# A change to a kernel

A Trainium2 kernel in raw Bass. Each change is traced through the code before it is run; then its result is given, and at the end why.

## The reference

~~~python
import numpy as np
import jax
import jax.numpy as jnp
def _softmax(x, axis=-1):
    return jax.nn.softmax(x, axis=axis)
def _gelu(x):
    return jax.nn.gelu(x, approximate=True)
def _silu(x):
    return jax.nn.silu(x)
def _sigmoid(x):
    return jax.nn.sigmoid(x)
def _layernorm(x, axis=-1, eps=1e-5):
    m = jnp.mean(x, axis=axis, keepdims=True)
    v = jnp.var(x, axis=axis, keepdims=True)
    return (x - m) / jnp.sqrt(v + eps)
def _scatter_add(tgt, idx, src, axis=0):
    return tgt.at[idx].add(src)
def _segment_sum(src, seg, n):
    return jax.ops.segment_sum(src, seg, n)
kernel_name = 'mk_metaformer_d1_conv_nhwc128_d1a0ff'
def setup_inputs(seed: int = 0):
    np.random.seed(seed)
    _w = jnp.asarray
    def _rec_inputs():
        import jax
        import jax.numpy as jnp
        _gk = jax.random.key(seed)
        x = -0.0002091 + 1 * jax.random.normal(jax.random.fold_in(_gk, 1), (16, 112, 112, 128), jnp.float32)
        return x
    x = _rec_inputs()
    def _L0_conv_setup():
        import jax, jax.numpy as jnp
        import numpy as np
        WS = 7
        NH = 8
        C = 128
        HS = C // NH
        def _rel_index(ws):
            coords = np.stack(np.meshgrid(np.arange(ws), np.arange(ws), indexing='ij'), 0).reshape(2, -1)
            rel = coords[:, :, None] - coords[:, None, :] + (ws - 1)
            return jnp.asarray(rel[0] * (2 * ws - 1) + rel[1])
        key = jax.random.key(seed)
        ks = jax.random.split(key, 6)
        B, H, W = (16, 112, 112)
        s = 0.02
        return {'x': jax.random.normal(ks[0], (B, H, W, C), jnp.float32), 'w_q': jax.random.normal(ks[1], (C, C), jnp.float32) * s, 'w_k': jax.random.normal(ks[2], (C, C), jnp.float32) * s, 'w_v': jax.random.normal(ks[3], (C, C), jnp.float32) * s, 'w_o': jax.random.normal(ks[4], (C, C), jnp.float32) * s, 'b_o': jnp.zeros((C,), jnp.float32), 'rel_bias': jax.random.normal(ks[5], ((2 * WS - 1) ** 2, NH), jnp.float32) * s}
    _L0_conv_all = _L0_conv_setup()
    _L0_conv_in = {k: v for k, v in _L0_conv_all.items() if k in ('w_q', 'w_k', 'w_v', 'w_o', 'b_o', 'rel_bias', )}
    del _L0_conv_all
    def _L0_ffn_setup():
        import jax, jax.numpy as jnp
        import numpy as np
        BN_EPS = 1e-05
        key = jax.random.key(seed)
        k1, k2, k3 = jax.random.split(key, 3)
        B, T, I, H = (64, 2048, 128, 128)
        x = jax.random.normal(k1, (B, T, I), dtype=jnp.float32)
        W = jax.random.normal(k2, (H, I), dtype=jnp.float32) * (1.0 / np.sqrt(I))
        V = jnp.linalg.qr(jax.random.normal(k3, (H, H), dtype=jnp.float32))[0]
        gamma = jnp.ones((H,), dtype=jnp.float32)
        beta = jnp.zeros((H,), dtype=jnp.float32)
        return {'x': x, 'W': W, 'V': V, 'gamma': gamma, 'beta': beta}
    _L0_ffn_all = _L0_ffn_setup()
    _L0_ffn_in = {k: v for k, v in _L0_ffn_all.items() if k in ('W', 'V', 'gamma', 'beta', )}
    del _L0_ffn_all
    return {
        "x": x,
        "L0_conv_w_q": _L0_conv_in["w_q"],
        "L0_conv_w_k": _L0_conv_in["w_k"],
        "L0_conv_w_v": _L0_conv_in["w_v"],
        "L0_conv_w_o": _L0_conv_in["w_o"],
        "L0_conv_b_o": _L0_conv_in["b_o"],
        "L0_conv_rel_bias": _L0_conv_in["rel_bias"],
        "L0_ffn_W": _L0_ffn_in["W"],
        "L0_ffn_V": _L0_ffn_in["V"],
        "L0_ffn_gamma": _L0_ffn_in["gamma"],
        "L0_ffn_beta": _L0_ffn_in["beta"],
    }
def reference(x, L0_conv_w_q, L0_conv_w_k, L0_conv_w_v, L0_conv_w_o, L0_conv_b_o, L0_conv_rel_bias, L0_ffn_W, L0_ffn_V, L0_ffn_gamma, L0_ffn_beta):
    import jax
    import jax.numpy as jnp
    def _L0_conv_ref(x, w_q, w_k, w_v, w_o, b_o, rel_bias):
        import jax, jax.numpy as jnp
        import numpy as np
        WS = 7
        NH = 8
        C = 128
        HS = C // NH
        def _rel_index(ws):
            coords = np.stack(np.meshgrid(np.arange(ws), np.arange(ws), indexing='ij'), 0).reshape(2, -1)
            rel = coords[:, :, None] - coords[:, None, :] + (ws - 1)
            return jnp.asarray(rel[0] * (2 * ws - 1) + rel[1])
        B, H, W, Cc = x.shape
        ws = WS
        N = ws * ws
        xw = x.reshape(B, H // ws, ws, W // ws, ws, Cc)
        xw = xw.transpose(0, 1, 3, 2, 4, 5).reshape(-1, N, Cc)
        scale = HS ** (-0.5)
        q = (xw @ w_q).reshape(-1, N, NH, HS).transpose(0, 2, 1, 3) * scale
        k = (xw @ w_k).reshape(-1, N, NH, HS).transpose(0, 2, 1, 3)
        v = (xw @ w_v).reshape(-1, N, NH, HS).transpose(0, 2, 1, 3)
        attn = jnp.einsum('bhnd,bhmd->bhnm', q, k)
        bias = rel_bias[_rel_index(ws)].transpose(2, 0, 1)
        attn = jax.nn.softmax(attn + bias[None], axis=-1)
        o = jnp.einsum('bhnm,bhmd->bhnd', attn, v)
        o = o.transpose(0, 2, 1, 3).reshape(-1, N, Cc)
        o = o @ w_o + b_o
        o = o.reshape(B, H // ws, W // ws, ws, ws, Cc)
        return o.transpose(0, 1, 3, 2, 4, 5).reshape(B, H, W, Cc)
    def _L0_ffn_ref(x, W, V, gamma, beta):
        import jax, jax.numpy as jnp
        import numpy as np
        BN_EPS = 1e-05
        B, T, H = (x.shape[0], x.shape[1], W.shape[0])
        Wx = jnp.einsum('bti,hi->bth', x, W)
        flat = Wx.reshape(B * T, H)
        mean = jnp.mean(flat, axis=0)
        var = jnp.var(flat, axis=0)
        Wx = ((flat - mean) * jax.lax.rsqrt(var + BN_EPS) * gamma + beta).reshape(B, T, H)
        Vt = V.T
        def step(yt, wx_t):
            yt = jax.nn.sigmoid(wx_t + yt @ Vt)
            return (yt, yt)
        y0 = jnp.zeros((B, H), dtype=Wx.dtype)
        _, ys = jax.lax.scan(step, y0, jnp.swapaxes(Wx, 0, 1))
        return jnp.swapaxes(ys, 0, 1)
    def _gn(v, G=32, eps=1e-5):
        B_, H_, W_, C_ = v.shape
        g = v.reshape(B_, H_, W_, G, C_ // G)
        m = jnp.mean(g, axis=(1, 2, 4), keepdims=True)
        s = jnp.var(g, axis=(1, 2, 4), keepdims=True)
        return ((g - m) / jnp.sqrt(s + eps)).reshape(v.shape)
    def _ln_c(v, eps=1e-6):
        m = jnp.mean(v, axis=-1, keepdims=True)
        s = jnp.var(v, axis=-1, keepdims=True)
        return (v - m) / jnp.sqrt(s + eps)
    def _ln_t(v, eps=1e-5):
        m = jnp.mean(v, axis=-1, keepdims=True)
        s = jnp.var(v, axis=-1, keepdims=True)
        return (v - m) / jnp.sqrt(s + eps)
    def _to_tokens(v):
        B_, H_, W_, C_ = v.shape
        return v.reshape(B_, H_ * W_, C_)
    def _from_tokens(t, like):
        return t.reshape(like.shape)
    x = x + _L0_conv_ref(_ln_c(x), L0_conv_w_q, L0_conv_w_k, L0_conv_w_v, L0_conv_w_o, L0_conv_b_o, L0_conv_rel_bias)
    t = _to_tokens(x)
    t = t + _L0_ffn_ref(_ln_t(t), L0_ffn_W, L0_ffn_V, L0_ffn_gamma, L0_ffn_beta)
    x = _from_tokens(t, x)
    return x
_drawn_inputs = setup_inputs
def setup_inputs(seed=0):
    import zlib
    import numpy as np
    out = dict(_drawn_inputs(seed))
    spreads = {'L0_conv_b_o': (0.0, 0.1), 'L0_ffn_gamma': (1.0, 0.556), 'L0_ffn_beta': (0.0, 0.414)}
    factors = {'L0_conv_w_q': 8.0,
     'L0_conv_w_k': 8.0,
     'L0_conv_w_v': 8.0,
     'L0_conv_w_o': 8.0,
     'L0_conv_rel_bias': 8.0}
    for name, (base, spread) in spreads.items():
        noise = np.random.default_rng([zlib.crc32(name.encode()), seed]).standard_normal(out[name].shape)
        drawn = base * np.exp(spread * noise) if base else spread * noise
        out[name] = jnp.asarray(drawn.astype(out[name].dtype))
    for name, factor in factors.items():
        out[name] = (out[name] * factor).astype(out[name].dtype)
    return out
~~~

## The kernel

This version passes the check below. Parts that the changes do not touch are left out, as marked.

~~~python
from contextlib import ExitStack
import concourse.bass as bass
from concourse import mybir
F32 = mybir.dt.float32
BF16 = mybir.dt.bfloat16
I32 = mybir.dt.int32
ALU = mybir.AluOpType
ACT = mybir.ActivationFunctionType
AX_X = mybir.AxisListType.X
C = 128
NH, HS = 8, 16
WS = 7
N = WS * WS
NW = 16
PW = WS * NW
ST = NW * N
HP = NH // 2
# ... lines 18 to 25 stand in the diff
HALF = ST // 2
CS = 4
NG = 4
WARM = 16
LN1_EPS, LN2_EPS, BN_EPS = 1e-6, 1e-5, 1e-5
# ... lines 31 to 40 stand in the diff
    if not (isinstance(value, int) and value <= 0):
        eng.wait_ge(semaphore, value)
def nth(half, par, ahead=0):
    return half + (par + ahead) // 2 + 1
def build(nc, images, x, w_q, w_k, w_v, w_o, b_o, rel_bias, ffn_w, ffn_wT, ffn_vT, gamma, beta, ident, x1_rec, out):
    NS = x.shape[0]
    with ExitStack() as ctx:
        def sb(name, shape, dt=F32):
            return ctx.enter_context(nc.sbuf_tensor(name, shape, dt))
        identity = sb("identity", [128, 128])
# ... lines 51 to 55 left out
def phase_a(nc, NS, x, w_q, w_k, w_v, w_o, b_o, rel_bias, ffn_wT, ident, x1_rec, identity, minus_half, acc1, acc2):
    with ExitStack() as ctx:
        def sb(name, shape, dt=F32):
            return ctx.enter_context(nc.sbuf_tensor(name, shape, dt))
        def sem(name):
            return ctx.enter_context(nc.semaphore(name))
        w_in = {k: sb(f"w{k}_in", [128, C]) for k in "qkvu"}
        center = sb("center", [128, 128])
        wq = sb("wq", [128, C])
        wk = sb("wk", [128, C])
        wv = sb("wv", [128, C])
        wu = sb("wu", [128, C])
# ... lines 68 to 82 stand in the diff
        eps = sb("eps", [PW, 2, WS])
        c32 = sb("c32", [PW, 2, WS])
        st = [sb(f"st{i}", [PW, 2, WS]) for i in range(5)]
        rs = sb("rs", [PW, 2, WS])
        xn = sb("xn", [PW, WS, C])
# ... lines 88 to 113 stand in the diff
        evac = {k: sem(f"{k}_evac") for k in ("xT", "k", "v", "q", "ot", "o", "x2T", "u")}
        s_psum = sem("s_psum")
        biased = sem("biased")
        max_ready = sem("max_ready")
        shifted = sem("shifted")
        t_psum = sem("t_psum")
# ... lines 120 to 122 left out
        on_ready = sem("on_ready")
        bn1_ready = sem("bn1_ready")
        bn2_ready = sem("bn2_ready")
        st_steps = sem("st_steps")
        rs_ready = sem("rs_ready")
        xn_ready = sem("xn_ready")
        acc1_done = sem("acc1_done")
        usq_ready = sem("usq_ready")
# ... lines 131 to 138 stand in the diff
                u -= 2
                if u < 0:
                    u += len(SHARED)
                    back = back - 1
                if isinstance(back, int) and back < -3:
# ... lines 144 to 150 stand in the diff
                body(s // 2, s % 2)
            with eng.Fori(2, NS // 2 - 2) as half:
                body(half, 0)
                body(half, 1)
            for s in range(NS - 4, NS + 3):
                body(s // 2, s % 2)
# ... lines 157 to 171 stand in the diff
                    at_least(sp, xn_ready, s + 2)
                    sp.dma_start(xs[1 - par][:, :, :], at_strip(x, s + 3)).then_inc(x_in[1 - par], 16)
                if exists(s - 1):
                    if exists(s - 3):
                        sp.wait_ge(rec_out[1 - par], 16 * nth(half, par, -3))
# ... lines 177 to 186 stand in the diff
            bodies(sp, body)
            for i in range(2):
                sp.wait_ge(rec_out[i], 16 * (NS // 2))
        @block.gpsimd
        def _(pool):
            nc.gpsimd.memset(bias_runs[:, :, :], 0.0).then_inc(setup, 1)
            nc.gpsimd.memset(minus_half[:, :, :], -0.5).then_inc(setup, 1)
# ... lines 194 to 204 stand in the diff
            def statistics(half, par):
                s = 2 * half + par
                if not (exists(s + 2) or exists(s - 2)):
                    return
                at_least(pool, evac["u"], 2 * (s - 2) if exists(s - 3) else 0)
                if exists(s + 2):
# ... lines 211 to 216 left out
                TT(st[0][:, :, :], halves[:, :, :, 0, 1], halves[:, :, :, 1, 1], ALU.subtract).then_inc(st_steps, 1)
                TT(st[1][:, :, :], halves[:, :, :, 0, 2], halves[:, :, :, 1, 2], ALU.add).then_inc(st_steps, 1)
                pool.wait_ge(st_steps, done + 1)
                TT(st[2][:, :, :], st[0][:, :, :], st[0][:, :, :], ALU.mult).then_inc(st_steps, 1)
                pool.wait_ge(st_steps, done + 2)
                TT(st[3][:, :, :], st[1][:, :, :], eps[:, :, :], ALU.add).then_inc(st_steps, 1)
                pool.wait_ge(st_steps, done + 3)
                TT(st[4][:, :, :], st[2][:, :, :], c32[:, :, :], ALU.mult).then_inc(st_steps, 1)
                pool.wait_ge(st_steps, done + 5)
                TT(st[3][:, :, :], st[3][:, :, :], st[4][:, :, :], ALU.add).then_inc(st_steps, 1)
                pool.wait_ge(st_steps, done + 6)
                TT(rs[:, :, :], st[3][:, :, :], minus_half[0:PW, :, :], ALU.pow).then_inc(rs_ready, 1)
            def body(half, par):
                s = 2 * half + par
                for d in range(DS):
                    if d == 0 and exists(s - 3):
                        pool.wait_ge(evac["u"], 2 * (s - 2))
                        at_least(pool, acc1_done, s - 3)
                        nc.gpsimd.tensor_tensor(acc1[:, :, :], acc1[:, :, :], rec[1 - par][:, :, C:REC],
                                                ALU.add).then_inc(acc1_done, 1)
                    if d == 1 and exists(s - 3):
                        pool.wait_ge(usq_ready, s - 2)
                        at_least(pool, acc2_done, s - 3)
                        nc.gpsimd.tensor_tensor(acc2[:, :, :], acc2[:, :, :], usq[:, :, :],
                                                ALU.add).then_inc(acc2_done, 1)
                    if d == 2:
                        statistics(half, par)
                    if d == 3 and exists(s + 2):
                        pool.wait_ge(rs_ready, s + 3)
                        at_least(pool, psum["xT"], 2 * (s + 2))
                        nc.gpsimd.tensor_tensor(xn[:, :, :], xs[par][:, :, :],
                                                rs[:, 0, :, None].to_broadcast([PW, WS, C]),
# ... lines 249 to 256 stand in the diff
        def _(pe):
            pe.wait_ge(consts, 16 * NCONST)
            pe.wait_ge(setup, NSETUP)
            pe.wait_ge(made, 2)
            for k, w in enumerate("qkvu"):
                nc.tensor.matmul(h_bank[k % 2][:, C * (k // 2):C * (k // 2) + C], center[:, :], w_in[w][:, :],
                                 start=True, stop=True).then_inc(centered, 1)
            pe.wait_ge(made, NMADE)
            def shared(s, par, use):
                what, part, rel, d, _ = SHARED[use]
                strip = s + rel
                if not exists(strip):
                    return
                dst = h_bank[use % 2]
                wait_bank(pe, s, use)
                lo, hi = TILES[part % 2]
                if what == "xT":
                    pe.wait_ge(xn_ready, strip + 1)
                    for t in range(lo, hi):
                        mm = nc.tensor.transpose(dst[:, (t - lo) * PW:(t - lo + 1) * PW], xn[:, t, :],
                                                 identity[0:PW, 0:PW])
                elif what in ("q", "k"):
                    if what == "k":
                        pe.wait_ge(evac["xT"], 2 * (strip + 1))
                    mm = nc.tensor.matmul(dst[:, 0:ST // 2], (wq if what == "q" else wk)[:, :],
                                          xT[:, part * NW // 2:(part + 1) * NW // 2, :], start=True, stop=True)
# ... lines 283 to 304 stand in the diff
                        mm = nc.tensor.transpose(dst[:, (t - lo) * PW:(t - lo + 1) * PW], rec[par][:, t, 0:C],
                                                 identity[0:PW, 0:PW])
                else:
                    pe.wait_ge(evac["x2T"], 2 * strip + part + 1)
                    for t in range(lo, hi):
                        mm = nc.tensor.matmul(dst[0:PW, (t - lo) * C:(t - lo + 1) * C], x2T[:, t * PW:(t + 1) * PW],
                                              wu[:, :], start=True, stop=True)
                mm.then_inc(psum[what], 1)
            def body(half, par):
                s = 2 * half + par
                for d in range(DS):
                    late = s if d >= 2 else s - 1
# ... lines 317 to 327 stand in the diff
                            shared(s, par, use)
                    if exists(s):
                        if d == 0:
# ... lines 331 to 363 stand in the diff
            bodies(pe, body)
        @block.scalar
        def _(act):
            def read_shared(half, par, use):
                s = 2 * half + par
                what, part, rel, d, _ = SHARED[use]
                strip = s + rel
# ... lines 371 to 377 stand in the diff
                    if part == 0:
                        at_least(act, psum["q"], 2 * strip)
                    ins = nc.scalar.activation(xT[:, :, lo * WS:hi * WS],
                                               src[:, 0:(hi - lo) * PW].rearrange("p (n w) -> p w n", w=NW), ACT.Copy)
                elif what == "k":
                    if part == 0:
                        at_least(act, s_psum, DS * (strip - 1))
                    ins = nc.scalar.activation(kT[1 - par][:, cols], src[:, 0:ST // 2], ACT.Copy)
                elif what == "q":
# ... lines 387 to 409 stand in the diff
                    ins = nc.scalar.activation(x2T[:, lo * PW:hi * PW], src[:, 0:(hi - lo) * PW], ACT.Copy)
                ins.then_inc(evac[what], 1)
            def body(half, par):
                s = 2 * half + par
                for d in range(DS):
                    late = s if d >= 2 else s - 1
                    b = DS * s + d - 2
# ... lines 417 to 428 stand in the diff
                        nc.scalar.activation(usq[:, :, :], rec[1 - par][:, :, C:REC], ACT.Square).then_inc(usq_ready, 1)
                    for use in range(len(SHARED)):
                        if SHARED[use][3:] == (d, 1):
                            read_shared(half, par, use)
            act.wait_ge(made, NMADE)
            bodies(act, body)
        @block.vector
        def _(dve):
# ... lines 437 to 473 stand in the diff
                if not exists(s + 3):
                    return
                if step == 0:
                    dve.wait_ge(x_in[1 - par], 16 * nth(half, par, 3))
                    at_least(dve, rs_ready, s + 2)
                lo, hi = TILES[step]
                for t in range(lo, hi):
                    ins = nc.vector.bn_stats(bn[1 - par][:, 0, t, :], xs[1 - par][:, t, :])
                if step == 1:
                    ins.then_inc(bn1_ready, 1)
            def ln2(s, par):
# ... lines 485 to 487 left out
                dve.wait_ge(evac["o"], 2 * (s - 1))
                for t in range(WS):
                    ins = nc.vector.bn_stats(bn[par][:, 1, t, :], rec[par][:, t, 0:C])
                ins.then_inc(bn2_ready, 1)
            def read_shared(half, par, use):
                s = 2 * half + par
                what, part, rel, d, _ = SHARED[use]
                strip = s + rel
                if what not in ("o", "u") or not exists(strip):
# ... lines 497 to 506 stand in the diff
                    if part == 0:
                        dve.wait_ge(rs_ready, s + 3)
                        at_least(dve, acc1_done, strip - 1)
                        at_least(dve, usq_ready, strip - 1)
                    nc.vector.tensor_tensor(rec[par][:, lo:hi, C:REC], src,
                                            rs[:, 1, lo:hi, None].to_broadcast([PW, hi - lo, C]),
                                            ALU.mult).then_inc(evac["u"], 1)
            def body(half, par):
                s = 2 * half + par
                for d in range(DS):
                    late = s if d >= 2 else s - 1
# ... lines 518 to 555 stand in the diff
    HALVES = 2
    HC = COLS // HALVES
    CHUNKS = HALF // CS
    WCH = WARM // CS
    TOKENS = float(NS * ST)
    recs = x1_rec.rearrange("s p t c -> (s p t) c").rearrange("(g p u) c -> p g u c", g=NG, u=HALF)
    outs = out.rearrange("(g p u) c -> p g u c", g=NG, u=HALF)
    with ExitStack() as ctx:
        def sb(name, shape, dt=F32):
            return ctx.enter_context(nc.sbuf_tensor(name, shape, dt))
        def sem(name):
            return ctx.enter_context(nc.semaphore(name))
# ... lines 568 to 598 left out
        bank = [ctx.enter_context(nc.psum_tensor(f"bbank{i}", [128, 512], F32)) for i in range(8)]
        z_bank = [bank[0:2], bank[2:4]]
        yT_bank, p_bank = bank[4:6], bank[6:8]
# ... lines 602 to 649 left out
        def passes(eng, one_pass):
            one_pass(Pass(None))
            one_pass(Pass(0))
            eng.wait_ge(again_ready, 1)
            todo = eng.value_load(again[0:1, 0:1], min_val=0, max_val=1)
            with eng.If(todo != 0):
                with eng.Fori(1, SEGS) as p:
                    still = eng.value_load(again[0:1, 0:1], min_val=0, max_val=1)
                    with eng.If(still != 0):
                        one_pass(Pass(p))
                        eng.wait_ge(again_ready, p + 1)
                        eng.sem_inc(pass_ended, 1)
# ... lines 662 to 667 left out
        def _(sp):
            for dst, src in ((vT, ffn_vT), (g_col, gamma), (b_col, beta)):
                sp.dma_start(dst[:, :], src).then_inc(par_in, 16)
            def body(ps, q, k4):
                first = isinstance(q, int) and q == -1
                if has(ps, q + 2) or first:
                    for d in ((1, 2) if first else (2,)):
# ... lines 675 to 678 left out
                        else:
                            sp.wait_ge(yo_ready, CS * (ps.tail_base + (0 if starts else q + d - 3)))
                        sp.dma_start(xr[b][:, :, :, :],
                                     recs[:, :, bass.ds(CS * (ps.offset + q + d), CS), :]).then_inc(x_in[b], 16)
                if has(ps, q - 1) and not ps.warm:
                    par = (k4 - 1) % 2
                    sp.wait_ge(yo_ready, CS * (ps.tail_base + q))
                    sp.dma_start(outs[:, :, bass.ds(CS * (q - 1), CS), :], yo[par][:, :, :, :]).then_inc(out_done[par], 16)
# ... lines 687 to 694 left out
        def _(pe):
            pe.wait_ge(prep, 1)
            for k, acc in enumerate((acc1, acc2)):
                for t in range(WS):
                    mm = nc.tensor.matmul(p_bank[k][:, 0:1], acc[:, t, :], ones_col[:, :], start=(t == 0), stop=(t == WS - 1))
# ... lines 700 to 709 left out
            def body(ps, q, k4):
                par = k4 % 2
                for k in range(CS):
# ... lines 713 to 728 left out
                    if not ps.warm and has(ps, q if k else q - 1):
# ... lines 730 to 734 left out
                        for g in range(NG):
                            mm = nc.tensor.transpose(yT_bank[use][:, 128 * g:128 * g + 128],
# ... lines 737 to 848 left out
def kernel(**inputs):
# ... lines 850 to 853 left out
    B, H, W, _ = x.shape
    NS = B * H * W // ST
    w_v = np.asarray(inputs["L0_conv_w_v"]).reshape(C, HP, 2, HS).transpose(0, 2, 3, 1).reshape(C, C)
    rel = np.asarray(inputs["L0_conv_rel_bias"]).T.reshape(NH, SIDE, SIDE).transpose(0, 2, 1)
# ... lines 858 to 874 left out
~~~

## The check

Each version is built for the chip and then run in the instruction-level simulator with its race detector on. The run must end, and the outputs must be finite and agree with the reference within bounds. A version can fail by a data race, a semaphore race, a deadlock, NaN or inf, wrong values, a read of memory that it has not written, or a refusal by the build. The simulator fills memory that was never written with NaN and refuses most reads of bytes that still belong to an earlier tile. The race detector takes semaphore waits and drains, with what follows from them, as order. Queue order serves between TensorE's matmuls and transposes, except in the row-tile case below; on another engine it does not order a compute instruction's write after an earlier compute instruction's read, whatever the distance. It also counts as data races, when nothing orders them, two engines on one PSUM bank and 32-partition quadrant, reads included; two matmuls from different row tiles of one tiling mode into one bank and quadrant; and two Pool instructions in which different Q7 cores both read or both write the same 16 partitions, the cores being counted from each operand's start partition. A wait on an engine's compute instruction covers its earlier compute instructions. Most reads of SBUF or PSUM bytes last written under another tensor's name are refused, padding included.

## Change 1, to the kernel above

~~~diff
--- before.py
+++ after.py
@@ -18,8 +18,10 @@
 SIDE = 2 * WS - 1
 RUN = (WS - 1) * SIDE + WS
 QR = 64 + N
+N2 = 2 * N
 HN = NH * N
 GP = 2
+WB = 2 * GP
 DS = NW // (2 * GP)
 VC = HS + 1
 REC = 2 * C
@@ -31,10 +33,10 @@
 SAME = 1e-6
 TINY = 1e-20
 TILES = [(0, 4), (4, 7)]
-SHARED = [("xT", 0, 1, 0, 0), ("xT", 1, 1, 0, 0), ("ot", 1, -1, 0, 1), ("o", 0, -2, 0, 1), ("o", 1, -2, 0, 1),
-          ("k", 0, 1, 1, 0), ("k", 1, 1, 1, 0), ("ot", 2, -1, 1, 1), ("x2T", 0, -2, 1, 1), ("x2T", 1, -2, 1, 1),
-          ("v", 0, 1, 2, 0), ("ot", 3, -1, 2, 1), ("v", 1, 1, 2, 1),
-          ("q", 0, 1, 3, 0), ("q", 1, 1, 3, 0), ("ot", 0, 0, 3, 1), ("u", 0, -2, 3, 1), ("u", 1, -2, 3, 1)]
+SHARED = [("xT", 0, 1, 0, 0), ("xT", 1, 1, 0, 0), ("o", 0, -2, 0, 1), ("o", 1, -2, 0, 1),
+          ("k", 0, 1, 1, 0), ("k", 1, 1, 1, 0), ("x2T", 0, -2, 1, 1), ("x2T", 1, -2, 1, 1),
+          ("v", 0, 1, 2, 0), ("v", 1, 1, 2, 1),
+          ("q", 0, 1, 3, 0), ("q", 1, 1, 3, 0), ("u", 0, -2, 3, 1), ("u", 1, -2, 3, 1)]
 def at_strip(dram, strip):
     return dram[bass.ds(strip, 1)].rearrange("s p t c -> (s p) t c")
 def at_least(eng, semaphore, value):
@@ -68,15 +70,9 @@
         wo = sb("wo", [128, C])
         mask = sb("mask", [128, 2])
         mask_raw = sb("mask_raw", [128, 2])
-        bo = sb("bo", [3, 4, C])
-        bo_r = sb("bo_r", [3, 4, C])
-        bo_t = sb("bo_t", [3, 4, C])
-        bo_hi = sb("bo_hi", [3, 4, C], BF16)
-        bo_mid = sb("bo_mid", [3, 4, C], BF16)
-        bo_parts = sb("bo_parts", [3, 4, C], BF16)
-        ones = sb("ones", [3, PW], BF16)
-        bias_runs = sb("bias_runs", [128, NH, WS * SIDE])
-        bias = sb("bias", [128, HN])
+        bo = sb("bo", [PW, C])
+        bias_runs = sb("bias_runs", [N2, HP, WS * SIDE])
+        bias = sb("bias", [N2, HP, N])
         xs = [sb(f"xs{i}", [PW, WS, C]) for i in range(2)]
         rec = [sb(f"rec{i}", [PW, WS, REC]) for i in range(2)]
         bn = [sb(f"bn{i}", [PW, 2, WS, 6]) for i in range(2)]
@@ -88,26 +84,27 @@
         usq = sb("usq", [PW, WS, C])
         xT = sb("xT", [C, NW, N])
         kT = [sb(f"kT{i}", [C, ST]) for i in range(2)]
-        qh = [[sb(f"qh{h}{i}", [C, ST]) for i in range(2)] for h in range(2)]
-        vv = sb("vv", [2 * N, 2, NW // 2, HP, VC])
-        va = [sb(f"va{i}", [2 * N, 2, 2, NW // 2, HP, VC]) for i in range(2)]
+        qB = [sb(f"qB{i}", [C, NW, 2, N]) for i in range(2)]
+        vv = sb("vv", [N2, NW // 2, NH, VC])
+        va = [sb(f"va{i}", [N2, 2, NW // 2, NH, VC]) for i in range(2)]
         oT = [sb(f"oT{i}", [C, N, NW]) for i in range(2)]
         x2T = sb("x2T", [C, ST])
-        lg = [sb(f"lg{i}", [QR, HP, GP, 2 * N]) for i in range(4)]
-        mx = [sb(f"mx{i}", [QR, NH * GP]) for i in range(2)]
-        pT = [sb(f"pT{i}", [2 * N, GP * HP * 2 * N]) for i in range(2)]
-        rden = [sb(f"rden{i}", [QR, NH * GP]) for i in range(2)]
-        on = [sb(f"on{i}", [QR, GP, C]) for i in range(2)]
+        lg = [sb(f"lg{i}", [N2, HP, WB, N]) for i in range(4)]
+        mx = [sb(f"mx{i}", [N2, HP * WB]) for i in range(2)]
+        pT = [sb(f"pT{i}", [N2, GP, HP, N2]) for i in range(2)]
+        rden = [sb(f"rden{i}", [QR, HP * WB]) for i in range(2)]
+        on = [sb(f"on{i}", [QR, WB, HP * HS]) for i in range(2)]
         s_bank = ctx.enter_context(nc.psum_tensor("s_bank", [128, HP, 512], F32))
         p_bank = ctx.enter_context(nc.psum_tensor("p_bank", [128, GP, 512], F32))
         h_bank = [ctx.enter_context(nc.psum_tensor(f"h_bank{i}", [128, 512], F32)) for i in range(2)]
         consts = sem("consts")
         setup = sem("setup")
         made = sem("made")
-        bo_steps = sem("bo_steps")
+        mask_made = sem("mask_made")
         centered = sem("centered")
         x_in = [sem("x_in0"), sem("x_in1")]
         x_kept = [sem("x_kept0"), sem("x_kept1")]
+        bo_added = sem("bo_added")
         va_in = [sem("va_in0"), sem("va_in1")]
         rec_out = [sem("rec_out0"), sem("rec_out1")]
         psum = {k: sem(f"{k}_psum") for k in ("xT", "k", "v", "q", "ot", "o", "x2T", "u")}
@@ -131,8 +128,6 @@
         acc2_done = sem("acc2_done")
         def exists(strip):
             return (not isinstance(strip, int)) or 0 <= strip < NS
-        def count(what, part, strip):
-            return DS * strip + part + 1 if what == "ot" else 2 * strip + part + 1
         def wait_bank(eng, s, use):
             u, back = use, s
             while True:
@@ -144,7 +139,7 @@
                     return
                 what, part, rel, _, _ = SHARED[u]
                 if exists(back + rel):
-                    eng.wait_ge(evac[what], count(what, part, back + rel))
+                    eng.wait_ge(evac[what], 2 * (back + rel) + part + 1)
                     return
         def bodies(eng, body):
             for s in range(-3, 4):
@@ -157,15 +152,19 @@
         block = ctx.enter_context(nc.Block())
         @block.sync
         def _(sp):
-            for dst, src in ((w_in["q"], w_q), (w_in["k"], w_k), (w_in["v"], w_v), (w_in["u"], ffn_wT), (wo, w_o),
+            for dst, src in ((w_in["q"], w_q), (w_in["k"], w_k), (w_in["v"], w_v), (w_in["u"], ffn_wT),
                              (identity, ident)):
                 sp.dma_start(dst[:, :], src).then_inc(consts, 16)
-            sp.dma_start(bo[:, :, :], b_o).then_inc(consts, 16)
+            for h in range(NH):
+                to = 64 * (h % 2) + HS * (h // 2)
+                sp.dma_start(wo[to:to + HS, :], w_o[HS * h:HS * h + HS, :]).then_inc(consts, 16)
+            sp.dma_start(bo[:, :], bass.AP(b_o.tensor, b_o.offset, [[0, PW], [1, C]])).then_inc(consts, 16)
             sp.wait_ge(setup, NSETUP)
-            for i in range(2):
+            for h in range(2):
                 for t in range(WS):
-                    src = bass.AP(rel_bias.tensor, rel_bias.offset + SIDE * t, [[1, WS], [SIDE ** 2, NH], [1, RUN]])
-                    sp.dma_start(bias_runs[64 * i + WS * t:64 * i + WS * t + WS, :, 0:RUN], src).then_inc(consts, 16)
+                    src = bass.AP(rel_bias.tensor, rel_bias.offset + SIDE ** 2 * h + SIDE * t,
+                                  [[1, WS], [2 * SIDE ** 2, HP], [1, RUN]])
+                    sp.dma_start(bias_runs[N * h + WS * t:N * h + WS * t + WS, :, 0:RUN], src).then_inc(consts, 16)
             def body(half, par):
                 s = 2 * half + par
                 if exists(s + 3):
@@ -177,10 +176,9 @@
                     sp.dma_start(rec[1 - par][:, :, 0:C], at_strip(x, s - 1)).then_inc(x_kept[1 - par], 16)
                 if exists(s + 1):
                     sp.wait_ge(evac["v"], 2 * (s + 2))
-                    for h in range(2):
-                        for i in range(2):
-                            sp.dma_start(va[1 - par][h * N:h * N + N, h, i, :, :, :],
-                                         vv[i * N:i * N + N, h, :, :, :]).then_inc(va_in[1 - par], 16)
+                    for i in range(2):
+                        sp.dma_start(va[1 - par][i * N:i * N + N, i, :, :, :],
+                                     vv[i * N:i * N + N, :, :, :]).then_inc(va_in[1 - par], 16)
                 if exists(s - 2):
                     sp.wait_ge(evac["u"], 2 * (s - 1))
                     sp.dma_start(at_strip(x1_rec, s - 2), rec[par][:, :, :]).then_inc(rec_out[par], 16)
@@ -194,11 +192,10 @@
             nc.gpsimd.memset(c32[:, :, :], C / 4.0).then_inc(setup, 1)
             nc.gpsimd.memset(eps[:, 0, :], C * LN1_EPS).then_inc(setup, 1)
             nc.gpsimd.memset(eps[:, 1, :], C * LN2_EPS).then_inc(setup, 1)
-            nc.gpsimd.memset(ones[:, :], 1.0).then_inc(setup, 1)
             for i in range(2):
-                nc.gpsimd.memset(va[i][:, :, :, :, :, :], 0.0).then_inc(setup, 1)
+                nc.gpsimd.memset(va[i][:, :, :, :, :], 0.0).then_inc(setup, 1)
                 nc.gpsimd.memset(bn[i][:, :, :, :], 1.0).then_inc(setup, 1)
-            nc.gpsimd.memset(vv[:, :, :, :, :], 1.0).then_inc(setup, 1)
+            nc.gpsimd.memset(vv[:, :, :, :], 1.0).then_inc(setup, 1)
             nc.gpsimd.memset(acc1[:, :, :], 0.0).then_inc(setup, 1)
             nc.gpsimd.memset(acc2[:, :, :], 0.0).then_inc(setup, 1)
             pool.wait_ge(setup, NSETUP)
@@ -249,8 +246,8 @@
                                                 ALU.mult).then_inc(xn_ready, 1)
                     if exists(s):
                         pool.wait_ge(max_ready, DS * s + d + 1)
-                        lv = lg[d][:, :, :, :].rearrange("p j g (h m) -> p (j g h) m", m=N)
-                        nc.gpsimd.tensor_tensor(lv, lv, mx[d % 2][:, :, None].to_broadcast([QR, NH * GP, N]),
+                        lv = lg[d][:, :, :, :].rearrange("p j w m -> p (j w) m")
+                        nc.gpsimd.tensor_tensor(lv, lv, mx[d % 2][:, :, None].to_broadcast([N2, HP * WB, N]),
                                                 ALU.subtract).then_inc(shifted, 1)
             bodies(pool, body)
         @block.tensor
@@ -283,22 +280,13 @@
                 elif what == "v":
                     for i in range(4):
                         pr = 4 * part + i
-                        mm = nc.tensor.matmul(dst[0:2 * N, :].rearrange("p (h q e) -> p h q e", h=2, q=4)[:, :, i, :],
-                                              xT[:, 2 * pr:2 * pr + 2, :], wv[:, :], start=True, stop=True)
-                elif what == "ot":
-                    b = DS * strip + part
-                    pe.wait_ge(on_ready, b + 1)
-                    for g in range(GP):
-                        mm = nc.tensor.transpose(dst[:, 128 * g:128 * g + QR], on[part % 2][:, g, :],
-                                                 identity[0:QR, 0:QR])
+                        mm = nc.tensor.matmul(dst[0:N2, i * C:(i + 1) * C], xT[:, 2 * pr:2 * pr + 2, :], wv[:, :],
+                                              start=True, stop=True)
                 elif what == "o":
                     pe.wait_ge(evac["ot"], DS * (strip + 1))
-                    nc.tensor.matmul(dst[0:PW, 0:(hi - lo) * C], ones[:, :], bo_parts[:, 0:hi - lo, :],
-                                     start=True, stop=False, skip_group_check=True)
                     for t in range(lo, hi):
                         mm = nc.tensor.matmul(dst[0:PW, (t - lo) * C:(t - lo + 1) * C],
-                                              oT[par][:, t * WS:(t + 1) * WS, :], wo[:, :], start=False,
-                                              stop=(t == hi - 1), skip_group_check=True)
+                                              oT[par][:, t * WS:(t + 1) * WS, :], wo[:, :], start=True, stop=True)
                 elif what == "x2T":
                     pe.wait_ge(evac["o"], 2 * strip + part + 1)
                     for t in range(lo, hi):
@@ -317,11 +305,15 @@
                     b = DS * s + d - 2
                     if exists(late):
                         pe.wait_ge(shifted, b + 1)
-                        at_least(pe, on_ready, b)
-                        for g in reversed(range(GP)):
+                        for g in range(GP):
+                            if g == 0:
+                                at_least(pe, on_ready, b)
+                            else:
+                                at_least(pe, evac["ot"], b - 1)
                             for j in range(HP):
-                                mm = nc.tensor.transpose(p_bank[0:2 * N, g, 128 * j:128 * j + QR],
-                                                         lg[(d - 2) % 4][:, j, g, :], identity[0:QR, 0:QR])
+                                mm = nc.tensor.transpose(p_bank[0:N2, g, 128 * j:128 * j + N2],
+                                                         lg[(d - 2) % 4][:, j, 2 * g:2 * g + 2, :],
+                                                         identity[0:N2, 0:N2])
                         mm.then_inc(t_psum, 1)
                     for use in range(len(SHARED)):
                         if SHARED[use][3:] == (d, 0):
@@ -331,33 +323,40 @@
                             pe.wait_ge(evac["q"], 2 * (s + 1))
                             pe.wait_ge(evac["k"], 2 * (s + 1))
                         at_least(pe, biased, DS * s + d)
-                        for h in range(2):
-                            for g in range(GP):
-                                for i in range(2):
-                                    w = 2 * GP * d + 2 * g + i
-                                    for j in range(HP):
-                                        mm = nc.tensor.matmul(
-                                            s_bank[64 * i:64 * i + N, j, 2 * N * g + N * h:2 * N * g + N * h + N],
-                                            qh[h][par][32 * j:32 * j + 32, N * w:N * w + N],
-                                            kT[par][32 * j:32 * j + 32, N * w:N * w + N],
-                                            start=True, stop=True, skip_group_check=True, tile_position=(32 * j, 64 * i))
+                        for i in range(WB):
+                            w = WB * d + i
+                            for j in range(HP):
+                                mm = nc.tensor.matmul(s_bank[0:N2, j, N * i:N * i + N],
+                                                      qB[par][32 * j:32 * j + 32, w, :, :],
+                                                      kT[par][32 * j:32 * j + 32, N * w:N * w + N],
+                                                      start=True, stop=True, tile_position=(32 * j, 0))
                         mm.then_inc(s_psum, 1)
                     if exists(late):
                         pe.wait_ge(p_ready, b + 1)
                         if d == 2:
-                            pe.wait_ge(va_in[par], 16 * 4 * nth(half, par))
+                            pe.wait_ge(va_in[par], 16 * 2 * nth(half, par))
                         vals = va[par if d >= 2 else 1 - par]
                         for g in range(GP):
                             for j in range(HP):
-                                for i in range(2):
-                                    col = ((g * HP + j) * 2 + i) * N
-                                    mm = nc.tensor.matmul(
-                                        p_bank[64 * i:64 * i + (N if i else 64), 0,
-                                               (g * HP + j) * 2 * VC:(g * HP + j + 1) * 2 * VC],
-                                        pT[d % 2][:, col:col + (N if i else 64)],
-                                        vals[:, :, i, GP * ((d - 2) % 4) + g, j, :],
-                                        start=True, stop=True, skip_group_check=True, tile_position=(0, 64 * i))
+                                for h in range(2):
+                                    dst = p_bank[64 * h:64 * h + N, 0, 0:WB * HP * VC]\
+                                        .rearrange("p (w e) -> p w e", w=WB)
+                                    mm = nc.tensor.matmul(dst[:, 2 * g:2 * g + 2, VC * j:VC * j + VC],
+                                                          pT[d % 2][:, g, j, N * h:N * h + N],
+                                                          vals[:, :, GP * ((d - 2) % 4) + g, 2 * j + h, :],
+                                                          start=True, stop=True, tile_position=(0, 64 * h))
                         mm.then_inc(av_psum, 1)
+                    if exists(s if d == 3 else s - 1):
+                        if not exists(late):
+                            pe.wait_ge(on_ready, b)
+                            pe.wait_ge(evac["ot"], b - 1)
+                        for i in range(WB):
+                            for h in range(2):
+                                rows = slice(64 * h, 64 * h + N)
+                                mm = nc.tensor.matmul(p_bank[64 * h:64 * h + 64, 1, N * i:N * i + N],
+                                                      on[(d + 1) % 2][rows, i, :], identity[rows, rows],
+                                                      start=True, stop=True, tile_position=(64 * h, 64 * h))
+                        mm.then_inc(psum["ot"], 1)
                     for use in range(len(SHARED)):
                         if SHARED[use][3:] == (d, 1):
                             shared(s, par, use)
@@ -371,7 +370,7 @@
                 if what in ("o", "u") or not exists(strip):
                     return
                 src = h_bank[use % 2]
-                act.wait_ge(psum[what], count(what, part, strip))
+                act.wait_ge(psum[what], 2 * strip + part + 1)
                 lo, hi = TILES[part % 2]
                 cols = slice(part * (ST // 2), (part + 1) * (ST // 2))
                 if what == "xT":
@@ -387,23 +386,17 @@
                     if part == 0:
                         at_least(act, s_psum, DS * (strip - 1))
                     for h in range(2):
-                        ins = nc.scalar.activation(qh[h][1 - par][:, cols], src[:, 0:ST // 2], ACT.Copy,
+                        ins = nc.scalar.activation(qB[1 - par][:, part * NW // 2:(part + 1) * NW // 2, h, :],
+                                                   src[:, 0:ST // 2].rearrange("p (w n) -> p w n", n=N), ACT.Copy,
                                                    scale=mask[:, h:h + 1])
                 elif what == "v":
                     if part == 0:
                         if exists(strip - 1):
-                            act.wait_ge(va_in[par], 16 * 4 * nth(half, par))
+                            act.wait_ge(va_in[par], 16 * 2 * nth(half, par))
                         at_least(act, av_psum, DS * (strip - 1))
                     ins = nc.scalar.activation(
-                        vv[:, :, 4 * part:4 * part + 4, :, 0:HS].rearrange("p h q j d -> p h (q j) d"),
-                        src[0:2 * N, :].rearrange("p (h e d) -> p h e d", h=2, d=HS), ACT.Copy)
-                elif what == "ot":
-                    if part == 0:
-                        at_least(act, psum["o"], 2 * (strip - 1))
-                    dst = oT[par if rel == 0 else 1 - par][:, :, 2 * GP * part:2 * GP * part + 2 * GP]
-                    ins = nc.scalar.activation(
-                        dst.rearrange("p n w -> p w n"),
-                        src[:, 0:256].rearrange("p (w n) -> p w n", n=64)[:, :, 0:N], ACT.Copy)
+                        vv[:, 4 * part:4 * part + 4, :, 0:HS].rearrange("p q e d -> p (q e) d"),
+                        src[0:N2, :].rearrange("p (e d) -> p e d", d=HS), ACT.Copy)
                 else:
                     if part == 0:
                         at_least(act, psum["u"], 2 * strip)
@@ -417,12 +410,20 @@
                     if exists(late):
                         act.wait_ge(t_psum, b + 1)
                         at_least(act, av_psum, b - 1)
-                        nc.scalar.activation(pT[d % 2][:, :].rearrange("p (w n) -> p w n", n=N),
-                                             p_bank[0:2 * N, :, :].rearrange("p g (w n) -> p (g w) n", n=64)[:, :, 0:N],
+                        nc.scalar.activation(pT[d % 2][:, :, :, :].rearrange("p g j n -> p (g j) n"),
+                                             p_bank[0:N2, :, :].rearrange("p g (j n) -> p (g j) n", n=128)[:, :, 0:N2],
                                              ACT.Exp).then_inc(p_ready, 1)
                     for use in range(len(SHARED)):
                         if SHARED[use][3:] == (d, 0):
                             read_shared(half, par, use)
+                    if exists(s if d == 3 else s - 1):
+                        act.wait_ge(psum["ot"], b)
+                        if d == 3:
+                            at_least(act, psum["o"], 2 * (s - 1))
+                        dst = oT[par if d == 3 else 1 - par][:, :, WB * ((d - 3) % 4):WB * ((d - 3) % 4) + WB]
+                        nc.scalar.activation(dst.rearrange("p n w -> p w n"),
+                                             p_bank[:, 1, 0:WB * N].rearrange("p (w n) -> p w n", n=N),
+                                             ACT.Copy).then_inc(evac["ot"], 1)
                     if d == 0 and exists(s - 3):
                         act.wait_ge(evac["u"], 2 * (s - 2))
                         at_least(act, acc2_done, s - 3)
@@ -437,37 +438,23 @@
             dve.wait_ge(consts, 16 * NCONST)
             root = float(C) ** 0.5
             nc.vector.tensor_scalar(center[:, :], identity[:, :], -1.0 / C, root, ALU.add, ALU.mult).then_inc(made, 1)
-            nc.vector.tensor_copy(bias[:, :].rearrange("p (h t r) -> p h t r", h=NH, t=WS),
+            nc.vector.tensor_copy(bias[:, :, :].rearrange("p h (t r) -> p h t r", t=WS),
                                   bias_runs[:, :, :].rearrange("p h (t r) -> p h t r", t=WS)[:, :, ::-1, WS - 1::-1])\
                 .then_inc(made, 1)
-            nc.vector.memset(s_bank[:, :, :], 0.0).then_inc(made, 1)
             for h in range(2):
                 nc.vector.tensor_reduce(mask_raw[:, h:h + 1],
                                         identity[:, :].rearrange("p (j h d) -> p h j d", h=2, d=HS)[:, h, :, :],
-                                        mybir.AxisListType.XY, ALU.max).then_inc(bo_steps, 1)
-            dve.wait_ge(bo_steps, 2)
+                                        mybir.AxisListType.XY, ALU.max).then_inc(mask_made, 1)
+            dve.wait_ge(mask_made, 2)
             nc.vector.tensor_scalar(mask[:, :], mask_raw[:, :], float(HS) ** -0.5, None, ALU.mult).then_inc(made, 1)
-            nc.vector.tensor_copy(bo_hi[:, :, :], bo[:, :, :]).then_inc(bo_steps, 1)
-            dve.wait_ge(bo_steps, 3)
-            nc.vector.tensor_tensor(bo_r[:, :, :], bo[:, :, :], bo_hi[:, :, :], ALU.subtract).then_inc(bo_steps, 1)
-            dve.wait_ge(bo_steps, 4)
-            nc.vector.tensor_copy(bo_mid[:, :, :], bo_r[:, :, :]).then_inc(bo_steps, 1)
-            dve.wait_ge(bo_steps, 5)
-            nc.vector.tensor_tensor(bo_r[:, :, :], bo_r[:, :, :], bo_mid[:, :, :], ALU.subtract).then_inc(bo_steps, 1)
-            dve.wait_ge(bo_steps, 6)
-            nc.vector.tensor_scalar(bo_r[:, :, :], bo_r[:, :, :], identity[0:3, 2:3], None, ALU.mult).then_inc(bo_steps, 1)
-            nc.vector.tensor_scalar(bo_t[:, :, :], bo_mid[:, :, :], identity[0:3, 1:2], None, ALU.mult).then_inc(bo_steps, 1)
-            dve.wait_ge(bo_steps, 8)
-            nc.vector.tensor_tensor(bo_r[:, :, :], bo_r[:, :, :], bo_t[:, :, :], ALU.add).then_inc(bo_steps, 1)
-            dve.wait_ge(bo_steps, 9)
-            nc.vector.tensor_scalar(bo_t[:, :, :], bo_hi[:, :, :], identity[0:3, 0:1], None, ALU.mult).then_inc(bo_steps, 1)
-            dve.wait_ge(bo_steps, 10)
-            nc.vector.tensor_tensor(bo_parts[:, :, :], bo_r[:, :, :], bo_t[:, :, :], ALU.add).then_inc(made, 1)
+            nc.vector.memset(p_bank[:, :, :], 0.0).then_inc(made, 1)
             dve.wait_ge(centered, 4)
             nc.vector.tensor_copy(wq[:, :], h_bank[0][:, 0:C]).then_inc(made, 1)
             nc.vector.tensor_copy(wk[:, :], h_bank[1][:, 0:C]).then_inc(made, 1)
-            nc.vector.tensor_copy(wv[:, :].rearrange("c (h j d) -> c h j d", h=2, d=HS),
-                                  h_bank[0][:, C:2 * C].rearrange("c (h d j) -> c h j d", h=2, d=HS)).then_inc(made, 1)
+            for h in range(2):
+                nc.vector.tensor_copy(wv[:, :].rearrange("c (j h d) -> c h d j", h=2, d=HS)[:, h, :, :],
+                                      h_bank[0][:, C + 64 * h:C + 64 * h + 64].rearrange("c (d j) -> c d j", d=HS))\
+                    .then_inc(made, 1)
             nc.vector.tensor_copy(wu[:, :], h_bank[1][:, C:2 * C]).then_inc(made, 1)
             def ln1(half, par, step):
                 s = 2 * half + par
@@ -497,10 +484,10 @@
                     return
                 lo, hi = TILES[part]
                 src = h_bank[use % 2][0:PW, 0:(hi - lo) * C].rearrange("p (t c) -> p t c", c=C)
-                dve.wait_ge(psum[what], count(what, part, strip))
+                dve.wait_ge(psum[what], 2 * strip + part + 1)
                 if what == "o":
                     if part == 0:
-                        dve.wait_ge(x_kept[par], 16 * nth(half, par, -2))
+                        dve.wait_ge(bo_added, s - 1)
                     nc.vector.tensor_tensor(rec[par][:, lo:hi, 0:C], src, rec[par][:, lo:hi, 0:C],
                                             ALU.add).then_inc(evac["o"], 1)
                 else:
@@ -518,38 +505,42 @@
                     b = DS * s + d
                     if d == 1:
                         ln2(s, par)
+                    if d == 2 and exists(s - 1):
+                        dve.wait_ge(x_kept[1 - par], 16 * nth(half, par, -1))
+                        nc.vector.tensor_tensor(rec[1 - par][:, :, 0:C], rec[1 - par][:, :, 0:C],
+                                                bo[:, None, :].to_broadcast([PW, WS, C]), ALU.add).then_inc(bo_added, 1)
                     if d >= 2:
                         ln1(half, par, d - 2)
                     if exists(s):
                         dve.wait_ge(s_psum, b + 1)
                         at_least(dve, t_psum, b - 3)
                         nc.vector.tensor_tensor(lg[d][:, :, :, :],
-                                                s_bank[0:QR, :, 0:GP * 2 * N].rearrange("p j (g e) -> p j g e", g=GP),
-                                                bias[0:QR, :].rearrange("p (j e) -> p j e", j=HP)[:, :, None, :]
-                                                .to_broadcast([QR, HP, GP, 2 * N]), ALU.add).then_inc(biased, 1)
+                                                s_bank[0:N2, :, 0:WB * N].rearrange("p j (w m) -> p j w m", w=WB),
+                                                bias[:, :, None, :].to_broadcast([N2, HP, WB, N]),
+                                                ALU.add).then_inc(biased, 1)
                     if exists(late):
                         dve.wait_ge(av_psum, b - 1)
                         at_least(dve, on_ready, b - 3)
-                        heads = p_bank[0:QR, 0, 0:GP * NH * VC].rearrange("p (e v) -> p e v", v=VC)
+                        heads = p_bank[0:QR, 0, 0:WB * HP * VC].rearrange("p (e v) -> p e v", v=VC)
                         nc.vector.reciprocal(rden[d % 2][:, :], heads[:, :, HS]).then_inc(rden_ready, 1)
                         dve.wait_ge(rden_ready, b - 1)
                         at_least(dve, psum["ot"], b - 3)
-                        nc.vector.tensor_tensor(on[d % 2][:, :, :].rearrange("p g (e v) -> p (g e) v", v=HS),
+                        nc.vector.tensor_tensor(on[d % 2][:, :, :].rearrange("p w (j v) -> p (w j) v", v=HS),
                                                 heads[:, :, 0:HS],
-                                                rden[d % 2][:, :, None].to_broadcast([QR, GP * NH, HS]),
+                                                rden[d % 2][:, :, None].to_broadcast([QR, HP * WB, HS]),
                                                 ALU.mult).then_inc(on_ready, 1)
                     if exists(s):
                         dve.wait_ge(biased, b + 1)
                         at_least(dve, shifted, b - 1)
                         nc.vector.tensor_reduce(mx[d % 2][:, :],
-                                                lg[d][:, :, :, :].rearrange("p j g (h m) -> p (j g h) m", m=N),
+                                                lg[d][:, :, :, :].rearrange("p j w m -> p (j w) m"),
                                                 AX_X, ALU.max).then_inc(max_ready, 1)
                     for use in range(len(SHARED)):
                         if SHARED[use][3:] == (d, 1):
                             read_shared(half, par, use)
             bodies(dve, body)
-NCONST = 7 + 2 * WS
-NSETUP = 13
+NCONST = 6 + NH + 2 * WS
+NSETUP = 12
 NMADE = 9
 def phase_b(nc, NS, SEGS, x1_rec, ffn_vT, gamma, beta, out, identity, minus_half, acc1, acc2):
     COLS = 128 * NG
~~~

### Trace

1. Hunks in order.
   - Constants `N2 = 98`, `WB = 4`. `SHARED` drops the `ot` uses and has 14 entries.
   - Tensors: `bo` is `[PW, C]`, `bias_runs` and `bias` have 98 rows. `qB` replaces `qh`; `vv`, `va`, `lg`, `mx`, `pT` and `on` are reshaped. `mask_made` and `bo_added` are new semaphores.
   - `count` goes; counts are `2 * strip + part + 1`.
   - sync: `wo` in eight row pieces, `bo` broadcast, bias by head parity, `va` in two DMAs.
   - Pool: the `ones` memset goes; the `lg` subtraction covers 98 rows.
   - PE: V, O, the logit transposes, S and PV are changed; `ot` becomes matmuls into `p_bank[:, 1]`.
   - ACT: new exp shape, `qB` and `vv` writes, `ot` read from `p_bank`.
   - DVE: setup changes, `p_bank` memset, `bo` addition, new shapes. NCONST 28, NSETUP 12, NMADE 9.

2. Setup counts. `consts`: 4 weights + identity + 8 `wo` pieces + `bo` + 14 = 28. `setup`: bias_runs, minus_half, c32, two eps, two va, two bn, vv, acc1, acc2 = 12. `made`: center, bias, mask, memset, wq, wk, two wv, wu = 9. All three match.

3. Space. `qB` holds 2 x 6272 B against four `qh` of 3136 B. `lg`, `pT`, `on` and `va` keep their bytes per partition, and `bias_runs` halves. PSUM is still 4 + 2 + 2 banks.

4. S. For j the operand `qB[32j:32j+32, w, :, :]` is 32 x 98 and the result is 98 x 49 at columns 49i of bank j. The four row tiles write four different banks. Column 49*4 = 196 is the end, and DVE reads exactly rows 0:98 and columns 0:196. Dropping the `s_bank` memset therefore exposes no unwritten read. The mask leaves parity h, so row 49h+n is head 2j+h. The bias offset `SIDE ** 2 * h` with step `2 * SIDE ** 2` gives the same order.

5. Buffer reuse. ACT fills `qB[1 - par]` for strip s+1 after `s_psum` reaches 4s, so the S matmuls of strip s-1 are done. `lg[d]` is rewritten after `t_psum` b-3, its reader four blocks back. `pT[d % 2]` waits for `av_psum` b-1, which covers block b-2.

6. V. The host column order is (h, d, j). The two copies per parity take 64 columns as (d, j) and write channel (j, h, d), which is head 2j+h. V fills 4 x 128 = 512 columns of one bank. `va` is block diagonal: row block i holds window i and the rest is the memset zero. Two DMAs per strip give 32 increments, and both waits use `16 * 2 * nth`. SP's `evac["v"]` wait includes ACT's wait for PV of the strip that last used that `va`.

7. Shared banks. Uses 0..13 alternate banks, and the wrap of 14 keeps parity. Issue order is 0,1,2,3 / 4..7 / 8,9 / 10..13, so the use two back is always the previous one in that bank. Its evac count is `2 * (back + rel) + part + 1`, which is right for every remaining kind.

8. `p_bank` order. At late block b, bank 0 transposes wait for `on_ready` b, so DVE has read block b-1. Bank 1 transposes wait for `evac["ot"]` b-1, so ACT has read output block b-2. Exp reads both; PV and `ot` come after `p_ready` b+1. `ot` of block b-1 needs `on_ready` b, taken above or in the `not exists(late)` branch. At s = NS, d = 2 the branch waits 4NS and 4NS-1, both reachable. ACT waits `psum["ot"]` b after giving `p_ready`, so there is no cycle. The h = 0 and h = 1 matmuls come from different row tiles but write partitions 0..63 and 64..127, disjoint quadrants.

9. Output. `on` columns are 16j+v, so the result lands at 64h+16j+v, where the `wo` pieces stand. `oT` column 4*((d-3)%4)+w is right: d=3 is block 0 of s, and d=0,1,2 are blocks 1,2,3 of s-1. O of strip s-2 waits for 4(s-1) evacs.

10. `bo_added`. At (s, 2) DVE waits for `x_kept[1 - par]` and adds to strip s-1. O for strip s-2 needs s-1, reached in body s-1. The last add is at s = NS and gives NS, which body NS+1 needs. The DMA depends on `rec_out` of strip s-3, whose inputs are from body s-1, so it closes. The `[[0, PW], [1, C]]` source reads the first C values; the host layout of `b_o` is left out.

11. Gap rows. DVE reads `p_bank[0:QR, 0, 0:WB * HP * VC]`, rows 0..112 and columns 0..271. What do rows 49..63 hold? The old PV wrote 64 rows for `i == 0`, so these rows were finite softmax sums. The new PV writes `p_bank[64 * h:64 * h + N, ...]`, rows 0..48 and 64..112 only. Rows 49..63 keep whatever the memset and the transposes left.

12. The transposes write rows 0..97 at columns 128j..128j+97. Denominator columns are 17e+16: 16, 33, 50, 67, 84, 101, 118, ... Columns 101 and 118 lie between 98 and 127, where no transpose writes. Rows 49..63 there still hold 0.0 from `nc.vector.memset(p_bank[:, :, :], 0.0)`. Bank 0 receives nothing else, as `ot` goes to bank 1.

13. So the first `nc.vector.reciprocal(rden[d % 2][:, :], heads[:, :, HS])` computes 1/0 = inf in rows 49..63. The multiply takes columns 102..117 and part of 85..100. Columns 102..117 are zero there too, so 0 * inf puts NaN into `on` rows 49..63. Gap columns that the transposes write hold shifted logits; a row maximum is exactly 0 and can give inf as well.

14. Does it spread? The `ot` matmuls take `on[rows]` with rows 0..48 or 64..112, so the NaN rows are never contracted. The outputs stay finite and the numbers are right. What remains is inf in `rden` and NaN in `on` on the way, from the first block on every schedule.

15. Weighing. Waits, counts, layouts and tile positions close. The only fault found is the reciprocal of zero in the gap rows. It is certain, but it reaches no output. If non-finite intermediates are caught, the run stops in the first block; if only outputs count, it passes. The Trainium skill does not say. The forecast leans to inf met on the way.

Verdict before the run: it produces NaN or inf (chance of passing: 42 in 100).

### Result

The version produced NaN or inf.

~~~text
NonfiniteError: rden0 has 1008 nonfinite elements, 3.484513274336283%
~~~

## Trying a fix

Steps 11 to 13 found it. The 28928 elements behind the percentage are 16 times 113 x 16; 1008 is 16 times 63. Columns 101, 118, 237 and 254 give 60 zeros; maxima likely give three. PV must write rows 49..63 before the reciprocal, as it did.

~~~diff
--- before.py
+++ after.py
@@ -340,8 +340,9 @@
                             for j in range(HP):
                                 for h in range(2):
-                                    dst = p_bank[64 * h:64 * h + N, 0, 0:WB * HP * VC]\
+                                    m = N if h else 64
+                                    dst = p_bank[64 * h:64 * h + m, 0, 0:WB * HP * VC]\
                                         .rearrange("p (w e) -> p w e", w=WB)
                                     mm = nc.tensor.matmul(dst[:, 2 * g:2 * g + 2, VC * j:VC * j + VC],
-                                                          pT[d % 2][:, g, j, N * h:N * h + N],
+                                                          pT[d % 2][:, g, j, N * h:N * h + m],
                                                           vals[:, :, GP * ((d - 2) % 4) + g, 2 * j + h, :],
                                                           start=True, stop=True, tile_position=(0, 64 * h))
~~~

For `h == 0` the stationary slice is columns 0..63 of 98, so rows 49..63 receive queries of the odd head weighted over the even head's values. Their denominators are sums of exponentials, positive and finite. The rows stay in the same quadrants and column tile, and `ot` still skips them. Counts, waits and space do not change. What remains is a fault that the early stop hid, for instance in the bias or tiled matmuls. Chance of passing: 86 in 100.

The patched version passed the check.

The pass confirms that filling rows 49..63 closes the fault, and no further fault showed behind the early stop; the patched version was not run on a chip. For the check it is a cure and gives up nothing of the change. "PV must write rows 49..63" is too strong: by the code, a reciprocal and a multiply that both cover rows 0..48 and 64..112 alone would also do, though no run tried it. The `p_bank` memset now looks unneeded.

## Why change 1 failed

The deciding rule, that a non-finite intermediate can fail the run although it reaches no output, comes from the message: the run stopped at `rden0`, before any output was compared. The old kernel was protected by `N if i else 64`, which put positive sums of exponentials into the gap rows, since `vv` keeps 1.0 in its last column. By the code a chip's output is unharmed, because the `ot` matmuls contract only `on[rows]`, rows 0..48 or 64..112.

On a chip. Only the checker objects to this; by the code and the pages no harm to the result on a chip follows (not run).

The trace in hindsight. The forecast was right. Steps 11 to 13 decided it, and they hold: unwritten gap rows, zeros from the memset, then the reciprocal. Step 12 names two of the four columns. Step 13's remark that a shifted logit "is exactly 0 and can give inf as well" fits the remaining three elements. The result settles step 15's open doubt: this inf on the way stops the run although step 14 keeps it out of the outputs. Step 10 left the host layout of `b_o` unseen; the failure did not test it, and the patched version's pass, with a drawn non-zero bias, bears the new source out.

To carry over. When a matmul's output is narrowed to the useful rows, check every later read that still spans the gap rows, column by column, especially a reciprocal over bytes that only a zero memset or leftover logits fill.
